# A change to a kernel

A Trainium2 kernel in raw Bass. Each change is traced through the code before it is run; then its result is given, and at the end why.

## The inputs

From the reference program:

~~~python
kernel_name = 'mk_adaln_d2_jaxref_r8_5e7a4c'
~~~

The reference program's inputs, by name, type and shape:

~~~text
L0_attn_x: float32 [8, 512, 128]
L0_attn_Wq: float32 [128, 1024]
L0_attn_Wk: float32 [128, 256]
L0_attn_Wv: float32 [128, 256]
L0_attn_Wo: float32 [1024, 128]
L0_ffn_w_gate: float32 [352, 128]
L0_ffn_w_up: float32 [352, 128]
L0_ffn_w_down: float32 [128, 352]
L0_c: float32 [8, 128]
L0_wmod: float32 [128, 768]
L1_attn_Wq: float32 [128, 128]
L1_attn_bq: float32 [128]
L1_attn_Wk: float32 [128, 128]
L1_attn_bk: float32 [128]
L1_attn_Wv: float32 [128, 128]
L1_attn_bv: float32 [128]
L1_attn_Wo: float32 [128, 128]
L1_attn_bo: float32 [128]
L1_attn_rel_bias_table: float32 [32, 16]
L1_attn_grep_W: float32 [8, 8]
L1_attn_grep_b: float32 [8]
L1_attn_grep_a: float32 [1, 16, 1, 1]
L1_ffn_w_gate: float32 [352, 128]
L1_ffn_w_up: float32 [352, 128]
L1_ffn_w_down: float32 [128, 352]
L1_c: float32 [8, 128]
L1_wmod: float32 [128, 768]
~~~

## The kernel

This version passes the check below. Parts that the changes do not touch are left out, as marked.

~~~python
from contextlib import ExitStack
import numpy as np
import concourse.bass as bass
from concourse import mybir
F32 = mybir.dt.float32
BF16 = mybir.dt.bfloat16
FP16 = mybir.dt.float16
I32 = mybir.dt.int32
ALU = mybir.AluOpType
ACT = mybir.ActivationFunctionType
X = mybir.AxisListType.X
B, L, D = 8, 512, 128
QT = L // 128
TILES = B * QT
H0, KV0, DH0 = 16, 4, 64
G0 = H0 // KV0
PAIRS = H0 // 2
LN_EPS = 1e-5
SHIFT = 1024.0
WSCALE = 1024.0
NR = 4
def modulation(nc, ctx, sb, c, wmod, out_t, out_bc, ident, tag):
    with ExitStack() as ex:
        def tsb(name, shape, dt=F32):
            return ex.enter_context(nc.sbuf_tensor(f"{tag}_{name}", shape, dt))
        def psb(name, shape, dt=F32):
            return ex.enter_context(nc.psum_tensor(f"{tag}_{name}", shape, dt))
# ... lines 28 to 37 left out
        pT = psb("pT", [D, 512])
        pM = psb("pM", [128, 2, 512])
# ... lines 40 to 47 left out
        def _(act):
            act.wait_ge(loaded, 32)
            nc.scalar.activation(e_sb[:], c_sb[:], ACT.Exp, scale=-1.0).then_inc(exped, 1)
# ... lines 51 to 69 left out
        def _(dve):
# ... lines 71 to 78 left out
            nc.vector.tensor_tensor(s_sb[:], c_sb[:], e_sb[:], ALU.mult).then_inc(silu_ok, 1)
# ... lines 80 to 87 left out
            for g in (0, 3):
                link(nc.vector.tensor_scalar(sgn[:], out_bc[:, :, g, :], 0.0, 2.0, ALU.is_ge, ALU.mult))
# ... lines 90 to 92 left out
                link(nc.vector.scalar_tensor_tensor(out=out_bc[:, :, g, :], in0=sgn[:], scalar=-1.0,
                                                    in1=mag[:], op0=ALU.add, op1=ALU.mult))
FIRST, LAST = -7, 66
LOOP_FROM, PERIOD, ROUNDS = 3, 16, 3
def pipeline():
    steps = {}
    for s in range(FIRST, LAST + 1):
        def pair(p):
            return 0 <= p < B * PAIRS
        def seq(off):
            b, r = divmod(s - off, 8)
# ... lines 104 to 134 stand in the diff
            slots[7].append(("LN", b, 2))
        if (b := seq(-6)) is not None:
            slots[4].append(("HT", b))
# ... lines 138 to 151 stand in the diff
    steps = pipeline()
    job, rope = {}, {}
    for s in range(FIRST, LAST + 1):
        for it in steps[s]:
            if it[0] in ("A", "K", "B", "M", "O", "V", "HT", "W"):
                job[it] = len(job)
            if it[0] in ("RS", "KS"):
                rope[it[1:]] = len(rope)
    ropes_in_order = list(rope)
    JOBS16 = job[("O", LOOP_FROM - 2 + PERIOD)] - job[("O", LOOP_FROM - 2)]
    ROPE16 = rope[(LOOP_FROM + 3 + PERIOD,)] - rope[(LOOP_FROM + 3,)]
    assert JOBS16 % 2 == 0 and ROPE16 % 2 == 0
    with ExitStack() as ex:
        def sb(name, shape, dt=F32):
            return ex.enter_context(nc.sbuf_tensor(f"a0_{name}", shape, dt))
        def psb(name, shape, dt=F32):
            return ex.enter_context(nc.psum_tensor(f"a0_{name}", shape, dt))
        def sem(name):
            return ex.enter_context(nc.semaphore(f"a0_{name}"))
        wq_hi = sb("wq_hi", [D, 2, H0 * DH0], FP16)
        wq_lo = sb("wq_lo", [D, 2, H0 * DH0], FP16)
        wk_hi = sb("wk_hi", [D, 2, KV0 * DH0], FP16)
        wk_lo = sb("wk_lo", [D, 2, KV0 * DH0], FP16)
# ... lines 175 to 182 stand in the diff
        stats = sb("stats", [128, QT, 6])
        mv = sb("mv", [128, QT, 2])
        veps = sb("veps", [128, QT])
        rstd = sb("rstd", [128, QT])
        xhat = sb("xhat", [128, QT, D])
# ... lines 188 to 195 stand in the diff
        qq = sb("qq", [128, 4, 2, 2, L], FP16)
        q_hl, q_hm = qq[:, :, 0, :, :], qq[0:DH0 + 1, :, 1, :, :]
        kk = sb("kk", [128, 2, KV0, 3, L], FP16)
        k_l1 = sb("k_l1", [DH0 + 1, 2, KV0, L], FP16)
        v_hi = sb("v_hi", [128, 2, QT, KV0, 66], FP16)
        v_lo = sb("v_lo", [128, 2, QT, KV0, DH0], FP16)
        nmx = sb("nmx", [128, 2, 8])
        nmx16 = sb("nmx16", [128, 2, 8], FP16)
        nmT = sb("nmT", [8, 2, 128], FP16)
        probs = sb("probs", [128, 2, QT, 2, L])
        wq = probs[:, 0, 0, :, :].rearrange("p h l -> p (h l)")
        wk = probs[:, 0, 1, 0, 0:KV0 * DH0]
        wv = probs[:, 0, 1, 0, KV0 * DH0:2 * KV0 * DH0]
        p_lo = sb("p_lo", [128, 2, QT, 2, L], FP16)
        rsum = sb("rsum", [128, 2, QT])
# ... lines 211 to 219 stand in the diff
        free = [sem("free0"), sem("free1")]
        ln_stat, ln_agg, ln_eps, ln_rstd, ln_done = (sem(n) for n in ("lnst", "lnag", "lnep", "lnrs", "lnx"))
        ht_done, v_hi_done, v_done = sem("ht"), sem("vhi"), sem("vd")
        rope_mul, rope_sum, rope_hi, rope_lo = sem("rmul"), sem("rsum"), sem("rhi"), sem("rlo")
        q_sent = [sem(f"qsent{k}") for k in range(4)]
        k_sent = [sem("ksent0"), sem("ksent1")]
        mx_done, mx16_done, mT_done = sem("mx"), sem("mx16"), sem("mT")
        m_sent = [sem("msent0"), sem("msent1")]
        s_done, exp_done, lo_pool, lo_dve = sem("sdone"), sem("edone"), sem("lop"), sem("lod")
# ... lines 229 to 237 stand in the diff
            def wait(self, s, value, per_turn):
                if self.i is not None:
                    self.eng.wait_ge(s, self.i * per_turn + value)
                elif value > 0:
                    self.eng.wait_ge(s, value)
            def pairs(self, s, count, per_pair):
                self.wait(s, count * per_pair, PERIOD * per_pair)
            def seqs(self, s, count, per_seq):
                self.wait(s, count * per_seq, 2 * per_seq)
            def jobs(self, s2, n, more):
                self.wait(s2[n % 2], n // 2 + more, JOBS16 // 2)
            def earlier(self, n, m):
                if n % 2 != m % 2:
                    self.jobs(free, m, 1)
            def ropes(self, s, count, per):
                self.wait(s, count * per, ROPE16 * per)
            def q_rows(self, p):
                self.wait(q_sent[p % 4], (p // 4 + 1) * 64, PERIOD // 4 * 64)
            def k_rows(self, b, m):
                self.wait(k_sent[m], (b + 1) * 96, 2 * 96)
            def rows_of(self, r):
                if r >= 0:
                    key = ropes_in_order[r]
                    (self.q_rows if len(key) == 1 else self.k_rows)(*key)
            def seq_index(self, b):
                return b if self.i is None else self.i * 2 + b
        def run(eng, item):
# ... lines 265 to 267 left out
            with eng.Fori(0, ROUNDS) as i:
                t = Turn(eng, i)
                for s in range(LOOP_FROM, LOOP_FROM + PERIOD):
                    for it in steps[s]:
                        item(t, it)
            for s in range(LOOP_FROM + PERIOD * ROUNDS, LAST + 1):
                for it in steps[s]:
                    item(Turn(eng, None), it)
        def x_tile(t, b, qt):
            if t.i is None:
                return x_sb[:, QT * b + qt, :]
            return x_sb[:, bass.ds(t.i * (2 * QT) + (QT * b + qt), 1), :].rearrange("p a d -> p (a d)")
        def x_seq(t, b):
            if t.i is None:
                return x_sb[:, QT * b:QT * (b + 1), :]
            return x_sb[:, bass.ds(t.i * (2 * QT) + QT * b, QT), :]
        @block.sync
# ... lines 285 to 291 stand in the diff
                if kind == "RL":
                    p, r, sl = it[1], rope[it[1:]], it[1] % 4
                    t.ropes(rope_lo, r + 1, 1)
                    for h in range(2):
                        rows = slice(DH0 * h, DH0 * (h + 1))
                        sp.dma_start(qq[0:DH0, sl, :, h, :], rhi[rows, r % NR:r % NR + 1, :].to_broadcast([DH0, 2, L])
                                     ).then_inc(q_sent[p % 4], 16)
                        sp.dma_start(qq[DH0:128, sl, 0, h, :], rlo[rows, r % NR, :]).then_inc(q_sent[p % 4], 16)
                elif kind == "KL":
                    b, m = it[1:]
                    r, par = rope[it[1:]], it[1] % 2
                    t.ropes(rope_lo, r + 1, 1)
                    for h in range(2):
                        rows, g = slice(DH0 * h, DH0 * (h + 1)), 2 * m + h
                        hi = rhi[rows, r % NR:r % NR + 1, :].to_broadcast([DH0, 2, L])
                        sp.dma_start(kk[0:DH0, par, g, 0:2, :], hi).then_inc(k_sent[m], 16)
                        sp.dma_start(kk[DH0:128, par, g, 0:3:2, :], hi).then_inc(k_sent[m], 16)
                        sp.dma_start(k_l1[0:DH0, par, g, :], rlo[rows, r % NR, :]).then_inc(k_sent[m], 16)
                elif kind == "M":
                    p = it[1]
                    t.jobs(free, job[it], 1)
                    sp.dma_start(qq[DH0:DH0 + 1, p % 4, 1, :, :].rearrange("o h (a c) -> o (h a) c", c=128),
                                 nmT[:, p % 2, :]).then_inc(m_sent[p % 2], 16)
            run(sp, item)
        @block.tensor
        def _(pe):
            pe.wait_ge(loaded, 96)
            pe.wait_ge(ready, 7)
            pe.wait_ge(swapped, 1)
# ... lines 321 to 327 stand in the diff
                    b = it[1]
# ... lines 329 to 397 stand in the diff
                        hi = probs[:, p % 2, kt, h, :].bitcast(BF16)[:, qt * 256 + 1:(qt + 1) * 256:2]
                        lo = p_lo[:, p % 2, kt, h, qt * 128:(qt + 1) * 128]
                        nc.tensor.matmul(out, hi, v_hi[:, b % 2, kt, g, 0:65], start=(kt == 0), stop=False)
                        nc.tensor.matmul(out[:, 0:DH0], hi, v_lo[:, b % 2, kt, g, :], start=False, stop=False)
                        last = nc.tensor.matmul(out, lo, v_hi[:, b % 2, kt, g, 0:65], start=False, stop=(kt == QT - 1))
                    if qt == QT - 1:
                        last.then_inc(o_done, 1)
                elif kind == "O":
                    p = it[1]
                    t.pairs(on_done, p + 1, 2)
                    for qt in range(QT):
                        last = nc.tensor.transpose(bank[:, qt * 128:(qt + 1) * 128], o_n[:, p % 2, qt, :], ident[:])
                elif kind == "W":
                    b = it[1]
                    t.earlier(n, job[("O", PAIRS * b + PAIRS - 1)])
                    for qt in range(QT):
                        for j in range(PAIRS):
                            last = nc.tensor.matmul(bank[:, qt * D:(qt + 1) * D], oT[:, j, qt * 128:(qt + 1) * 128],
                                                    wo[:, j, :], start=(j == 0), stop=(j == PAIRS - 1))
                if n is not None:
                    last.then_inc(full[n % 2], 1)
            run(pe, item)
        @block.scalar
        def _(act):
            act.wait_ge(loaded, 96)
            nc.scalar.activation(ident16[:], ident[:], ACT.Copy).then_inc(ready, 1)
            for whole, hi in ((wq, wq_hi[:, 0, :]), (wk, wk_hi[:, 0, :]), (wv, wv_hi[:])):
                nc.scalar.activation(hi, whole, ACT.Copy, scale=WSCALE).then_inc(w_hi_done, 1)
            def item(t, it):
# ... lines 427 to 433 stand in the diff
                    bi = t.seq_index(b)
                    col = (lambda k: modT[:, k, b:b + 1]) if t.i is None else (lambda k: modT[:, k, bass.ds(bi, 1)])
                    t.seqs(ht_done, b, 1)
# ... lines 437 to 452 stand in the diff
                    t.ropes(rope_sum, r + 1, 1)
                    t.rows_of(r - NR)
# ... lines 455 to 461 stand in the diff
                                         scale=1.0 / SHIFT).then_inc(mx16_done, 1)
                elif kind == "M":
                    p = it[1]
                    t.wait(m_sent[p % 2], p // 2 * 16, PERIOD // 2 * 16)
                    nc.scalar.activation(nmT[:, p % 2, :], bank[0:8, 0:64].bitcast(FP16),
                                         ACT.Copy).then_inc(free[n % 2], 1)
                elif kind == "O":
                    p = it[1]
                    b, j = divmod(p, PAIRS)
                    nc.scalar.activation(oT[:, j, :], bank, ACT.Copy).then_inc(free[n % 2], 1)
            run(act, item)
        @block.vector
        def _(dve):
            n_link = [0]
            nc.vector.memset(k_l1[DH0:DH0 + 1, :, :, :], SHIFT).then_inc(ready, 1)
            nc.vector.memset(v_hi[:, :, :, :, DH0:DH0 + 1], 1.0).then_inc(ready, 1)
            nc.vector.memset(kk[DH0:128, :, :, 1, :], 0.0).then_inc(ready, 1)
            nc.vector.memset(kk[0:DH0, :, :, 2, :], 0.0).then_inc(ready, 1)
            dve.wait_ge(loaded, 96)
            dve.wait_ge(w_hi_done, 3)
            for whole, hi, lo in ((wq, wq_hi[:, 0, :], wq_lo[:, 0, :]), (wk, wk_hi[:, 0, :], wk_lo[:, 0, :]),
                                  (wv, wv_hi[:], wv_lo[:])):
                nc.vector.scalar_tensor_tensor(out=lo, in0=whole, scalar=WSCALE, in1=hi, op0=ALU.mult,
                                               op1=ALU.subtract)
            nc.vector.drain()
            for w, heads in ((wq_hi, H0), (wq_lo, H0), (wk_hi, KV0), (wk_lo, KV0)):
# ... lines 488 to 491 left out
            def item(t, it):
                kind = it[0]
                n = job.get(it)
                if kind == "LN" and it[2] == 0:
                    b = it[1]
                    for qt in range(QT):
                        last = nc.vector.bn_stats(stats[:, qt, :], x_tile(t, b, qt))
                    nc.vector.drain()
                    for qt in range(QT):
                        last = nc.vector.bn_aggr(mv[:, qt, :], stats[:, qt, :])
                    last.then_inc(ln_agg, 1)
                elif kind == "LN" and it[2] == 2:
                    b = it[1]
                    t.seqs(ln_rstd, b + 1, 1)
                    if b >= 1:
                        t.jobs(full, job[("HT", b - 1)], 1)
                    for qt in range(QT):
# ... lines 509 to 541 stand in the diff
                elif kind == "D" and it[3] == QT - 1:
                    p, h, _ = it[1:]
                    t.wait(o_done, 2 * p + h + 1, 2 * PERIOD)
                    out = ps_o[:, h, 0:QT * 65].rearrange("p (a c) -> p a c", c=65)
                    nc.vector.reciprocal(rsum[:, h, :], out[:, :, DH0]).then_inc(o_rec, 1)
                    t.wait(o_rec, 2 * p + h + 1, 2 * PERIOD)
                    nc.vector.tensor_tensor(o_n[:, p % 2, :, h * DH0:(h + 1) * DH0], out[:, :, 0:DH0],
                                            rsum[:, h, :].unsqueeze(2).to_broadcast([128, QT, DH0]),
                                            ALU.mult).then_inc(on_done, 1)
                elif kind == "W":
                    b = it[1]
# ... lines 553 to 559 stand in the diff
        def _(pool):
            nc.gpsimd.memset(eps[:], LN_EPS).then_inc(ready, 1)
            nc.gpsimd.memset(half[:], -0.5).then_inc(ready, 1)
            pool.wait_ge(ready, 7)
            def item(t, it):
                kind = it[0]
                if kind == "LN" and it[2] == 1:
                    b = it[1]
                    t.seqs(ln_agg, b + 1, 1)
                    nc.gpsimd.tensor_tensor(veps[:], mv[:, :, 1], eps[:], ALU.add).then_inc(ln_eps, 1)
                    t.seqs(ln_eps, b + 1, 1)
                    nc.gpsimd.tensor_tensor(rstd[:], veps[:], half[:], ALU.pow).then_inc(ln_rstd, 1)
# ... lines 572 to 580 stand in the diff
                    t.ropes(rope_hi, r + 1, 1)
                    nc.gpsimd.tensor_tensor(rlo[:, r % NR, :], rot[:, r % 2, :], rhi[:, r % NR, :],
                                            ALU.subtract).then_inc(rope_lo, 1)
                elif kind == "HL":
                    b = it[1]
# ... lines 586 to 594 stand in the diff
                elif kind == "W":
                    b = it[1]
                    t.jobs(free, job[it], 1)
                    nc.gpsimd.tensor_tensor(x_seq(t, b), x_seq(t, b), yg[:], ALU.add).then_inc(x_done, 1)
            run(pool, item)
BLK = 16
INNER = 352
KB, NB = D // BLK, INNER // BLK
# ... lines 603 to 609 left out
def fp4_scales(eng, x, amax, scale, rinv):
    eng.tensor_reduce(amax, x, axis=X, op=ALU.max, apply_absolute_value=True)
    eng.drain()
    eng.tensor_scalar(scale, amax, 1.0 / 6.0, TINY, ALU.mult, ALU.max)
# ... lines 614 to 616 left out
    eng.tensor_scalar(rinv, amax, TIE_DOWN, None, ALU.mult)
    eng.drain()
def ffn_weights(nc, ex, ident, dram, tag, w_gu, w_dn):
    with ExitStack() as e2:
# ... lines 621 to 630 left out
        def _(sp):
            sp.wait_ge(zeroed, 1)
            for a, name in ((0, "w_gate"), (1, "w_up")):
                sp.dma_start(wf[:, 3 * a * D:(3 * a + 2) * D].rearrange("p (t k) -> p t k", k=D),
                             dram[name][0:256, :].rearrange("(t p) k -> p t k", p=128)).then_inc(loaded, 16)
                sp.dma_start(wf[0:96, (3 * a + 2) * D:(3 * a + 3) * D],
                             dram[name][256:INNER, :]).then_inc(loaded, 16)
            sp.dma_start(wf[:, 6 * D:], dram["w_down"]).then_inc(loaded, 16)
        @block.vector
        def _(dve):
# ... lines 641 to 644 left out
            nc.vector.tensor_tensor(wr[:], w[:], sc[:, 2, :].unsqueeze(2).to_broadcast([128, n, BLK]), ALU.mult)
# ... lines 646 to 648 left out
            nc.vector.tensor_scalar(wm[:], wm[:], MAGIC, MAGIC, ALU.mult, ALU.max)
# ... lines 650 to 652 left out
            nc.vector.tensor_tensor(wr[:], wr[:], wm[:], ALU.subtract)
            nc.vector.drain()
            nc.vector.tensor_tensor(w[:], wr[:], sc[:, 1, :].unsqueeze(2).to_broadcast([128, n, BLK]),
                                    ALU.mult).then_inc(quantized, 1)
        @block.tensor
        def _(pe):
            pe.wait_ge(quantized, 1)
            for a in range(2):
                for k, (k0, rows) in enumerate(K_TILES):
                    src = wf[0:rows, (3 * a + k) * D:(3 * a + k + 1) * D]
                    nc.tensor.transpose(pt[:, a, k0:k0 + rows], src, ident[0:rows, 0:rows])
            for k, (k0, rows) in enumerate(K_TILES):
# ... lines 665 to 668 left out
        def _(act):
# ... lines 670 to 672 left out
            for k, (k0, rows) in enumerate(K_TILES):
                nc.scalar.activation(w_dn[0:rows, k, :], pt[0:rows, 2, k * D:(k + 1) * D], ACT.Copy)
def ffn(nc, x_sb, mod_bc, ident, dram, tag):
    with ExitStack() as ex:
        def sb(name, shape, dt=F32):
            return ex.enter_context(nc.sbuf_tensor(f"{tag}_{name}", shape, dt))
        def psb(name, shape):
            return ex.enter_context(nc.psum_tensor(f"{tag}_{name}", shape, F32))
# ... lines 681 to 684 left out
        ffn_weights(nc, ex, ident, dram, tag, w_gu, w_dn)
# ... lines 686 to 706 left out
        yg = sb("yg", [128, QT, D])
        ps_h = psb("ps_h", [D, QT * 128])
        ps_gu = psb("ps_gu", [128, 2, 2, 512])
        ps_t = psb("ps_t", [128, 2, 512])
        ps_y = psb("ps_y", [128, QT, D])
# ... lines 712 to 720 left out
        def _(pe):
# ... lines 722 to 731 left out
            def turn(g, half):
# ... lines 733 to 735 left out
                for t in range(2):
                    n0 = (2 * half + t) * INNER
                    for k, (k0, rows) in enumerate(K_TILES):
# ... lines 739 to 742 left out
            def down(g, half):
# ... lines 744 to 746 left out
                for t in range(2):
                    for k, (k0, rows) in enumerate(K_TILES):
# ... lines 749 to 802 left out
        def _(dve):
            def hidden(g, half):
                dve.wait_ge(sig_ok, 2 * g + half + 1)
                part = h2[:, 2 * half:2 * half + 2, :]
                nc.vector.tensor_tensor(part, sig[:], ps_gu[:, :, 0, 0:INNER], ALU.mult)
                nc.vector.drain()
                nc.vector.tensor_tensor(part, part, ps_gu[:, :, 1, 0:INNER], ALU.mult).then_inc(gu_read, 1)
            def scaled(x, r, s, n):
                nc.vector.tensor_reduce(s[:, 0, :], x, axis=X, op=ALU.max, apply_absolute_value=True)
                nc.vector.drain()
                nc.vector.tensor_scalar(s[:, 1, :], s[:, 0, :], -1.0 / 6.0, -TINY, ALU.mult, ALU.min)
# ... lines 814 to 816 left out
                nc.vector.tensor_scalar(s[:, 2, :], s[:, 0, :], -TIE_DOWN, None, ALU.mult)
                nc.vector.drain()
                return nc.vector.tensor_tensor(r[:], x, s[:, 2, :].unsqueeze(2).to_broadcast([128, n, BLK]), ALU.mult)
            def negated_round(r, c):
# ... lines 821 to 824 left out
                return nc.vector.scalar_tensor_tensor(out=rf, in0=cf, scalar=LIFT, in1=rf, op0=ALU.add,
                                                      op1=ALU.subtract)
            for i in STEPS:
                if has(i):
                    hidden(i, 0)
                if has(i + 1):
                    g = i + 1
                    dve.wait_ge(xhat_ok, QT * (g + 1))
                    nc.vector.tensor_tensor(h[:], xhat[:], mod_bc[:, g:g + 1, 2, :].to_broadcast([128, QT, D]), ALU.mult)
# ... lines 834 to 857 left out
                if has(i - 1):
# ... lines 859 to 861 left out
                    nc.vector.tensor_tensor(yg[:], ps_y[:], mod_bc[:, g:g + 1, 3, :].to_broadcast([128, QT, D]),
                                            ALU.mult).then_inc(y_read, 1)
                    nc.vector.drain()
                    nc.vector.tensor_tensor(x, x, yg[:], ALU.add)
# ... lines 866 to 869 left out
        def _(pool):
# ... lines 871 to 874 left out
            for i in STEPS:
                if has(i - 1):
# ... lines 877 to 880 left out
                    nc.gpsimd.tensor_tensor(q2[:], r2[:], s2[:, 1, :].unsqueeze(2).to_broadcast([128, QT * NB, BLK]),
                                            ALU.mult).then_inc(q2_ok, 1)
                if has(i + 1):
# ... lines 884 to 887 left out
                    nc.gpsimd.tensor_tensor(q1[:], r1[:], s1[:, 1, :].unsqueeze(2).to_broadcast([128, QT * KB, BLK]),
                                            ALU.mult).then_inc(q1_ok, 1)
                if has(i + 2):
# ... lines 891 to 893 left out
                    nc.gpsimd.tensor_tensor(negm[:], consts[:, 2, :], mv[:, :, 0], ALU.subtract)
# ... lines 895 to 899 left out
                    nc.gpsimd.tensor_tensor(shift[:], negm[:], rstd[:], ALU.mult).then_inc(rstd_ok, 1)
# ... lines 901 to 905 left out
def layer1_weights(nc, ex, mod_bc, ident, dram, tag, w_all, b_hl, wo_g, bo_hl, bias, grep_a):
    with ExitStack() as e2:
# ... lines 908 to 925 left out
        loaded, masked, turned, biased, b_hi_ok, lo_ok, moved = (
            e2.enter_context(nc.semaphore(f"{tag}_{n}"))
            for n in ("loaded", "masked", "turned", "biased", "bhi", "lo", "moved"))
# ... lines 929 to 932 left out
        def _(sp):
            loads = [(w[:, k, :], dram[n]) for k, n in enumerate(("wq", "wk", "wv", "wo"))]
            loads += [(mask[:], dram["mask"]), (bq[:], dram["bq"].rearrange("(p o) -> p o", o=1)),
                      (gb[:], dram["gb"].rearrange("(o n) -> o n", o=1)),
                      (table[:].rearrange("p n h -> p (n h)"),
                       dram["table"].rearrange("(o n) h -> o (n h)", o=1).to_broadcast([128, NBUCK * H1])),
# ... lines 939 to 961 left out
        def _(dve):
# ... lines 963 to 981 left out
            nc.vector.tensor_tensor(bo_lo[:], bo_g[:], bo_hl[0:1, :], ALU.subtract).then_inc(lo_ok, 1)
# ... lines 983 to 998 left out
def layer1_attention(nc, x_sb, modT, mod_bc, ident, dram):
    tag = "a1"
    with ExitStack() as ex:
        def sb(name, shape, dt=F32):
            return ex.enter_context(nc.sbuf_tensor(f"{tag}_{name}", shape, dt))
        def psb(name, shape):
            return ex.enter_context(nc.psum_tensor(f"{tag}_{name}", shape, F32))
# ... lines 1006 to 1046 left out
        free = [sem("free0"), sem("free1")]
# ... lines 1048 to 1050 left out
        job = {}
# ... lines 1052 to 1070 left out
        def wait_full(eng, *key):
            n = job[key]
            eng.wait_ge(full[n % 2], n // 2 + 1)
        def wait_free(eng, *key):
            n = job[key]
            if n >= 2:
                eng.wait_ge(free[n % 2], n // 2)
# ... lines 1078 to 1082 left out
        def _(pe):
            pe.wait_ge(ready, 1)
            def turn_in(r):
                pe.wait_ge(xhat_ok, B * (r + 1))
                for half in range(2):
# ... lines 1088 to 1091 left out
                    last.then_inc(full[job["HT", r, half] % 2], 1)
            def project(r, b):
# ... lines 1094 to 1098 left out
                nc.tensor.matmul(out, ones[:], b_hl[:, cols], start=False,
                                 stop=True).then_inc(full[job["KVG", r, b] % 2], 1)
            for r in range(-1, QT + 1):
# ... lines 1102 to 1105 left out
                if has(r - 1):
                    pe.wait_ge(on_ok, r)
                    for half in range(2):
# ... lines 1109 to 1112 left out
                        last.then_inc(full[job["OT", r - 1, half] % 2], 1)
# ... lines 1114 to 1116 left out
                if has(r - 1):
                    for half in range(2):
                        wait_free(pe, "Y", r - 1, half)
                        bank = bank_of("Y", r - 1, half)
                        turned_out = job["OT", r - 1, half]
                        pe.wait_ge(free[turned_out % 2], turned_out // 2 + 1)
# ... lines 1123 to 1127 left out
                        last.then_inc(full[job["Y", r - 1, half] % 2], 1)
# ... lines 1129 to 1148 left out
        def _(act):
# ... lines 1150 to 1157 left out
            def modulate(r):
                if r >= 1:
                    act.wait_ge(q_ok, r)
                for half in range(2):
# ... lines 1162 to 1168 left out
                    last.then_inc(free[job["HT", r, half] % 2], 1)
            def keep(r, b):
# ... lines 1171 to 1175 left out
                nc.scalar.activation(qkvg[:, r % 2, b, cols], bank_of("KVG", r, b)[:, 0:cols.stop - cols.start],
                                     ACT.Copy).then_inc(free[job["KVG", r, b] % 2], 1)
            for r in range(-1, QT + 1):
# ... lines 1179 to 1183 left out
                if has(r - 1):
                    if r >= 2:
                        wait_full(act, "Y", r - 2, 1)
                    for half in range(2):
                        wait_full(act, "OT", r - 1, half)
                        nc.scalar.activation(oT[:, half * HB:(half + 1) * HB, :].rearrange("p b n -> p (b n)"),
                                             bank_of("OT", r - 1, half), ACT.Copy
                                             ).then_inc(free[job["OT", r - 1, half] % 2], 1)
# ... lines 1192 to 1199 left out
                if has(r):
# ... lines 1201 to 1204 left out
                    nc.scalar.activation(ps_p[:], score[:, 0:HB, :, :], ACT.Exp).then_inc(prob_ok, 1)
                    nc.scalar.activation(prob[:], score[:, HB:B, :, :], ACT.Exp).then_inc(prob_ok, 1)
        @block.gpsimd
        def _(pool):
# ... lines 1209 to 1212 left out
            def spread(r):
# ... lines 1214 to 1221 left out
                nc.gpsimd.tensor_tensor(shift[:, r % 2, :], negm[:], rstd[:, r % 2, :], ALU.mult).then_inc(rstd_ok, 1)
# ... lines 1223 to 1225 left out
            for r in range(QT):
# ... lines 1227 to 1229 left out
                for t in range(HB, B):
                    nc.gpsimd.tensor_tensor(s_prod[:, t, :, :],
                                            qkvg[:, r % 2, t:t + 1, 0:D].to_broadcast([128, B, D]),
                                            qkvg[:, r % 2, :, D:2 * D], ALU.mult).then_inc(s_mul_pool, 1)
                pool.wait_ge(gate_ok, r + 1)
                nc.gpsimd.tensor_tensor(gbias[:], gate[:].unsqueeze(2).to_broadcast([128, B, B, H1]), bias[:],
                                        ALU.mult).then_inc(gbias_ok, 1)
# ... lines 1237 to 1239 left out
                for t in range(HB, B):
                    if r >= 1:
                        pool.wait_ge(p_sum, B * r)
                    nc.gpsimd.tensor_tensor(p_prod[:, t, :, :].rearrange("p s (h d) -> p s h d", d=DH1),
                                            prob[:, t - HB, :, :].unsqueeze(3).to_broadcast([128, B, H1, DH1]),
                                            qkvg[:, r % 2, :, 2 * D:3 * D].rearrange("p s (h d) -> p s h d", d=DH1),
                                            ALU.mult).then_inc(p_mul_pool, 1)
        @block.vector
        def _(dve):
# ... lines 1249 to 1258 left out
            def score_sum(t, per, n):
                s, value = (s_mul_dve, per * HB + t + 1) if t < HB else (s_mul_pool, per * HB + t - HB + 1)
                dve.wait_ge(s, value)
                nc.vector.tensor_reduce(score[:, t, :, :].rearrange("p s h -> p (s h)"),
                                        s_prod[:, t, :, :].rearrange("p s (h d) -> p (s h) d", d=DH1),
                                        axis=X, op=ALU.add).then_inc(s_sum, 1)
            def normalise_out(r):
# ... lines 1266 to 1268 left out
                nc.vector.tensor_tensor(o_n[:].rearrange("p t (h d) -> p t h d", d=DH1),
                                        ps_o[:].rearrange("p t (h d) -> p t h d", d=DH1),
                                        rden[:].unsqueeze(3).to_broadcast([128, B, H1, DH1]),
                                        ALU.mult).then_inc(on_ok, 1)
            def residual(r):
                for half in range(2):
                    wait_full(dve, "Y", r, half)
                    x = x_tiles(r, half * HB, (half + 1) * HB)
                    nc.vector.tensor_tensor(x, bank_of("Y", r, half).rearrange("p (b d) -> p b d", d=D), x,
                                            ALU.add).then_inc(free[job["Y", r, half] % 2], 1)
            statistics(0)
            statistics(1)
            for r in range(QT):
# ... lines 1282 to 1293 left out
                for k in range(HB):
                    nc.vector.tensor_tensor(s_prod[:, k, :, :], ps_q[:, k:k + 1, :].to_broadcast([128, B, D]),
                                            qkvg[:, r % 2, :, D:2 * D], ALU.mult).then_inc(s_mul_dve, 1)
# ... lines 1297 to 1313 left out
                nc.vector.tensor_tensor(score[:], score[:], mx[:].unsqueeze(2).to_broadcast([128, B, B, H1]),
                                        ALU.subtract).then_inc(score_ok, 1)
# ... lines 1316 to 1318 left out
                for k in range(HB):
                    if r >= 1:
                        dve.wait_ge(p_sum, B * (r - 1) + 2 * k + 1)
                    nc.vector.tensor_tensor(p_prod[:, k, :, :].rearrange("p s (h d) -> p s h d", d=DH1),
                                            ps_p[:, k, :, :].unsqueeze(3).to_broadcast([128, B, H1, DH1]),
                                            qkvg[:, r % 2, :, 2 * D:3 * D].rearrange("p s (h d) -> p s h d", d=DH1),
                                            ALU.mult).then_inc(p_mul_dve, 1)
# ... lines 1326 to 1334 left out
        def sb(name, shape, dt=F32):
            return ex.enter_context(nc.sbuf_tensor(name, shape, dt))
# ... lines 1337 to 1372 left out
def tables():
# ... lines 1374 to 1376 left out
    cos = np.tile(np.cos(emb).T, (2, 1)).astype(np.float32) / np.float32(WSCALE)
    sin = np.sin(emb).T.astype(np.float32) / np.float32(WSCALE)
    sin[:DH0 // 2] *= -1
    sin = np.tile(sin, (2, 1))
# ... lines 1381 to 1395 left out
~~~

## The check

Each version is built for the chip and then run in the instruction-level simulator with its race detector on. The run must end, and the outputs must be finite and agree with the reference within bounds. A version can fail by a data race, a semaphore race, a deadlock, NaN or inf, wrong values, a read of memory that it has not written, or a refusal by the build. The simulator fills memory that was never written with NaN and refuses most reads of bytes that still belong to an earlier tile. The race detector takes semaphore waits and drains, with what follows from them, as order. Queue order serves between TensorE's matmuls and transposes, except in the row-tile case below; on another engine it does not order a compute instruction's write after an earlier compute instruction's read, whatever the distance. It also counts as data races, when nothing orders them, two engines on one PSUM bank and 32-partition quadrant, reads included; two matmuls from different row tiles of one tiling mode into one bank and quadrant; and two Pool instructions in which different Q7 cores both read or both write the same 16 partitions, the cores being counted from each operand's start partition. A wait on an engine's compute instruction covers its earlier compute instructions. Most reads of SBUF or PSUM bytes last written under another tensor's name are refused, padding included.

## Change 1, to the kernel above

~~~diff
--- before.py
+++ after.py
@@ -104,31 +104,32 @@
             return b if r == 0 and 0 <= b < B else None
         slots = [[] for _ in range(8)]
         if pair(s):
-            for kt in range(QT):
-                slots[2 * kt].append(("C", s, kt))
+            for i in range(8):
+                slots[i].append(("C", s, i))
         if (b := seq(10)) is not None:
             slots[0].append(("W", b))
-        if pair(s + 1):
-            slots[0].append(("MX", s + 1))
-        if pair(s - 2):
-            slots[2].append(("O", s - 2))
+        if pair(s + 2):
+            for i in range(4):
+                slots[2 * i].append(("B", s + 2, i))
         if pair(s + 3):
-            slots[1].append(("A", s + 3, 0))
-            slots[2].append(("A", s + 3, 1))
+            slots[1].append(("A", s + 3))
             slots[3].append(("RS", s + 3))
             slots[4].append(("RH", s + 3))
             slots[5].append(("RL", s + 3))
         if pair(s + 1):
-            slots[3].append(("M", s + 1))
-        if pair(s + 2):
-            for i in range(8):
-                slots[i].append(("B", s + 2, i))
+            slots[2].append(("MX", s + 1))
+            slots[4].append(("M", s + 1))
+        if pair(s - 2):
+            slots[3].append(("O", s - 2))
         if pair(s - 1):
-            for n, k in enumerate((2, 3, 4, 5, 6, 6, 7, 7)):
-                slots[k].append(("D", s - 1, n // 4, n % 4))
+            slots[0].append(("L", s - 1, 7))
+            for n, k in enumerate((0, 1, 2, 3, 4, 5)):
+                slots[k].append(("D", s - 1, (n + 2) // 4, (n + 2) % 4))
         if pair(s):
-            for n, k in enumerate((1, 1, 3, 3, 5, 5, 7, 7)):
-                slots[k].append(("L", s, n // 2, n % 2))
+            for n in range(2):
+                slots[6 + n].append(("D", s, 0, n))
+            for i in range(7):
+                slots[i + 1].append(("L", s, i))
         if (b := seq(-7)) is not None:
             slots[5].append(("LN", b, 0))
             slots[6].append(("LN", b, 1))
@@ -138,14 +139,12 @@
             slots[5].append(("HL", b))
         if (b := seq(-5)) is not None:
             for m in range(2):
-                slots[3 + m].append(("K", b, m, 0))
-                slots[3 + m].append(("K", b, m, 1))
-                slots[5 + m].append(("KS", b, m))
-                slots[6 + m].append(("KH", b, m))
-                slots[7].append(("KL", b, m))
+                slots[2 + 3 * m].append(("K", b, m))
+                slots[4 + 2 * m].append(("KS", b, m))
+                slots[5 + 2 * m].append(("KH", b, m))
+                slots[6 + m].append(("KL", b, m))
         if (b := seq(-4)) is not None:
-            slots[5].append(("V", b, 0))
-            slots[6].append(("V", b, 1))
+            slots[5].append(("V", b))
         steps[s] = [it for sl in slots for it in sl]
     return steps
 def layer0_attention(nc, x_sb, modT, mod_bc, ident, dram):
@@ -175,8 +174,7 @@
         wv_hi = sb("wv_hi", [D, KV0 * DH0], FP16)
         wv_lo = sb("wv_lo", [D, KV0 * DH0], FP16)
         wo = sb("wo", [128, PAIRS, D])
-        cos = sb("cos", [128, L])
-        sin = sb("sin", [128, L])
+        cossin = sb("cossin", [128, 2, L])
         ident16 = sb("ident16", [128, 128], FP16)
         half = sb("half", [128, QT])
         eps = sb("eps", [128, QT])
@@ -188,8 +186,7 @@
         hT = sb("hT", [D, L])
         hT_hi = sb("hT_hi", [D, 2, L], FP16)
         hT_lo = sb("hT_lo", [D, 2, L], FP16)
-        rc = sb("rc", [128, 2, L])
-        rs = sb("rs", [128, 2, L])
+        rcs = sb("rcs", [128, 2, 2, L])
         rot = sb("rot", [128, 2, L])
         rhi = sb("rhi", [128, NR, L], FP16)
         rlo = sb("rlo", [128, NR, L], FP16)
@@ -211,9 +208,9 @@
         o_n = sb("o_n", [128, 2, QT, 128])
         oT = sb("oT", [128, PAIRS, L])
         yg = sb("yg", [128, QT, D])
-        ps_s = psb("ps_s", [128, 2, 2, L])
+        ps_s = psb("ps_s", [128, 2, L])
         ps_o = psb("ps_o", [128, 2, 512])
-        ps_m = psb("ps_m", [128, 2, 512])
+        ps_m = psb("ps_m", [128, 2, 2, 512])
         loaded, ready = sem("loaded"), sem("ready")
         swapped, w_hi_done = sem("swapped"), sem("whi")
         full = [sem("full0"), sem("full1")]
@@ -229,9 +226,8 @@
         o_done, o_rec, on_done, oT_done, wo_done, yg_done, x_done = (
             sem(n) for n in ("od", "orec", "ond", "otd", "wod", "ygd", "xd"))
         block = ex.enter_context(nc.Block())
-        LO_ENGINE = ["pool"] * 6 + ["dve"] * 2
-        N_DVE = LO_ENGINE.count("dve")
-        N_POOL = 8 - N_DVE
+        LO_DVE, LO_POOL = (2, 6), (0, 1, 3, 4, 5, 7)
+        N_DVE, N_POOL = len(LO_DVE), len(LO_POOL)
         class Turn:
             def __init__(self, eng, i):
                 self.eng, self.i = eng, i
@@ -285,7 +281,7 @@
         def _(sp):
             for dst, src in ((wq, dram["wq"]), (wk, dram["wk"]), (wv, dram["wv"]),
                              (wo[:], dram["wo"].rearrange("(j p) n -> p j n", p=128)),
-                             (cos[:], dram["cos"]), (sin[:], dram["sin"])):
+                             (cossin[:, 0, :], dram["cos"]), (cossin[:, 1, :], dram["sin"])):
                 sp.dma_start(dst, src).then_inc(loaded, 16)
             def item(t, it):
                 kind = it[0]
@@ -321,7 +317,7 @@
             def item(t, it):
                 kind = it[0]
                 n = job.get(it)
-                bank = ps_m[:, n % 2, :] if n is not None else None
+                bank = ps_m[:, n % 2, 0, :] if n is not None else None
                 if n is not None:
                     t.jobs(free, n, 0)
                 if kind == "HT":
@@ -329,69 +325,63 @@
                     t.seqs(ln_done, b + 1, QT)
                     for qt in range(QT):
                         last = nc.tensor.transpose(bank[:, qt * 128:(qt + 1) * 128], xhat[:, qt, :], ident[:])
-                elif kind == "A":
-                    p, swap = it[1:]
-                    b, j = divmod(p, PAIRS)
+                elif kind in ("A", "K"):
+                    b, j = divmod(it[1], PAIRS) if kind == "A" else it[1:]
+                    w_hi, w_lo = (wq_hi, wq_lo) if kind == "A" else (wk_hi, wk_lo)
                     t.seqs(ht_done, b + 1, 1)
-                    hi, lo = (w[:, swap, j * 128:(j + 1) * 128] for w in (wq_hi, wq_lo))
-                    nc.tensor.matmul(bank, hi, hT_hi[:, b % 2, :], start=True, stop=False)
-                    nc.tensor.matmul(bank, hi, hT_lo[:, b % 2, :], start=False, stop=False)
-                    last = nc.tensor.matmul(bank, lo, hT_hi[:, b % 2, :], start=False, stop=True)
-                elif kind == "K":
-                    b, m, swap = it[1:]
-                    t.seqs(ht_done, b + 1, 1)
-                    hi, lo = (w[:, swap, m * 128:(m + 1) * 128] for w in (wk_hi, wk_lo))
-                    nc.tensor.matmul(bank, hi, hT_hi[:, b % 2, :], start=True, stop=False)
-                    nc.tensor.matmul(bank, hi, hT_lo[:, b % 2, :], start=False, stop=False)
-                    last = nc.tensor.matmul(bank, lo, hT_hi[:, b % 2, :], start=False, stop=True)
+                    for swap in range(2):
+                        out = ps_m[:, n % 2, swap, :]
+                        hi, lo = (w[:, swap, j * 128:(j + 1) * 128] for w in (w_hi, w_lo))
+                        nc.tensor.matmul(out, hi, hT_hi[:, b % 2, :], start=True, stop=False)
+                        nc.tensor.matmul(out, hi, hT_lo[:, b % 2, :], start=False, stop=False)
+                        last = nc.tensor.matmul(out, lo, hT_hi[:, b % 2, :], start=False, stop=True)
                 elif kind == "V":
-                    b, v = it[1:]
-                    for k in range(2):
-                        qt = 2 * v + k
+                    b = it[1]
+                    for qt in range(QT):
                         hi, lo = (w[:, b % 2, qt * 128:(qt + 1) * 128] for w in (hT_hi, hT_lo))
-                        part = bank[:, k * 256:(k + 1) * 256]
+                        part = ps_m[:, n % 2, qt // 2, qt % 2 * 256:(qt % 2 + 1) * 256]
                         nc.tensor.matmul(part, hi, wv_hi[:], start=True, stop=False)
                         nc.tensor.matmul(part, hi, wv_lo[:], start=False, stop=False)
                         last = nc.tensor.matmul(part, lo, wv_hi[:], start=False, stop=True)
                 elif kind == "B":
                     p, i = it[1:]
                     b, j = divmod(p, PAIRS)
-                    h, qt = divmod(i, QT)
                     r = rope[(p,)]
                     if i == 0:
                         t.ropes(rope_hi, r + 1, 1)
                         if j == 0:
                             for m in range(2):
                                 t.k_rows(b, m)
-                    last = nc.tensor.matmul(bank, rhi[:, r % NR, qt * 128:(qt + 1) * 128],
-                                            kk[:, b % 2, 2 * j // G0, 1 + h, :], start=True, stop=True)
+                    for k in range(2):
+                        h, qt = divmod(2 * i + k, QT)
+                        last = nc.tensor.matmul(ps_m[:, n % 2, k, :], rhi[:, r % NR, qt * 128:(qt + 1) * 128],
+                                                kk[:, b % 2, 2 * j // G0, 1 + h, :], start=True, stop=True)
                 elif kind == "M":
                     p = it[1]
                     t.pairs(mx16_done, p + 1, 1)
                     last = nc.tensor.transpose(bank[0:8, 0:64].bitcast(FP16), nmx16[:, p % 2, :], ident16[:])
                 elif kind == "C":
-                    p, kt = it[1:]
+                    p, i = it[1:]
+                    h, kt = divmod(i, QT)
                     b, j = divmod(p, PAIRS)
                     g = 2 * j // G0
-                    if kt == 0:
+                    if i == 0:
                         t.q_rows(p)
                         t.wait(m_sent[p % 2], (p // 2 + 1) * 16, PERIOD // 2 * 16)
-                    t.wait(exp_done, 4 * p + kt - 1, 4 * PERIOD)
-                    for h in range(2):
-                        nc.tensor.matmul(ps_s[:, kt % 2, h, :], kk[:, b % 2, g, 0, kt * 128:(kt + 1) * 128],
-                                         q_hl[:, p % 4, h, :], start=True, stop=False)
-                        last = nc.tensor.matmul(ps_s[:, kt % 2, h, :], k_l1[:, b % 2, g, kt * 128:(kt + 1) * 128],
-                                                q_hm[:, p % 4, h, :], start=False, stop=True)
-                    last.then_inc(s_done, 1)
+                    t.wait(exp_done, 8 * p + i - 1, 8 * PERIOD)
+                    nc.tensor.matmul(ps_s[:, i % 2, :], kk[:, b % 2, g, 0, kt * 128:(kt + 1) * 128],
+                                     q_hl[:, p % 4, h, :], start=True, stop=False)
+                    nc.tensor.matmul(ps_s[:, i % 2, :], k_l1[:, b % 2, g, kt * 128:(kt + 1) * 128],
+                                     q_hm[:, p % 4, h, :], start=False, stop=True).then_inc(s_done, 1)
                 elif kind == "D":
                     p, h, qt = it[1:]
                     b, j = divmod(p, PAIRS)
                     g = 2 * j // G0
                     if h == 0 and qt == 0:
-                        t.pairs(lo_pool, p + 1, N_POOL)
-                        t.pairs(lo_dve, p + 1, N_DVE)
-                        t.jobs(free, job[("V", b, 1)], 1)
+                        t.jobs(free, job[("V", b)], 1)
                     if qt == 0:
+                        t.wait(lo_pool, p * N_POOL + sum(i < QT * (h + 1) for i in LO_POOL), N_POOL * PERIOD)
+                        t.wait(lo_dve, p * N_DVE + sum(i < QT * (h + 1) for i in LO_DVE), N_DVE * PERIOD)
                         t.wait(on_done, 2 * (p - 1) + h + 1, 2 * PERIOD)
                     out = ps_o[:, h, qt * 65:qt * 65 + 65]
                     for kt in range(QT):
@@ -427,7 +417,7 @@
                 kind = it[0]
                 n = job.get(it)
                 if kind in ("HT", "V", "M", "O"):
-                    bank = ps_m[:, n % 2, :]
+                    bank = ps_m[:, n % 2, 0, :]
                     t.jobs(full, n, 1)
                 if kind == "HT":
                     b = it[1]
@@ -437,16 +427,17 @@
                     nc.scalar.activation(hT_hi[:, b % 2, :], bank, ACT.Identity, bias=col(0), scale=col(1))
                     nc.scalar.activation(hT[:], bank, ACT.Identity, bias=col(0), scale=col(1)).then_inc(free[n % 2], 1)
                 elif kind == "V":
-                    b, v = it[1:]
-                    nc.scalar.activation(v_hi[:, b % 2, 2 * v:2 * v + 2, :, 0:DH0],
-                                         bank.rearrange("p (a g d) -> p a g d", a=2, d=DH0),
+                    b = it[1]
+                    nc.scalar.activation(v_hi[:, b % 2, :, :, 0:DH0],
+                                         ps_m[:, n % 2, :, :].rearrange("p a (c g d) -> p (a c) g d", c=2, d=DH0),
                                          ACT.Copy, scale=1.0 / WSCALE).then_inc(v_hi_done, 1)
                 elif kind == "C":
-                    p, kt = it[1:]
-                    t.wait(s_done, 4 * p + kt + 1, 4 * PERIOD)
+                    p, i = it[1:]
+                    h, kt = divmod(i, QT)
+                    t.wait(s_done, 8 * p + i + 1, 8 * PERIOD)
                     if kt == 0:
-                        t.pairs(o_done, p - 1, 2)
-                    nc.scalar.activation(probs[:, p % 2, kt, :, :], ps_s[:, kt % 2, :, :], ACT.Exp,
+                        t.wait(o_done, 2 * (p - 2) + h + 1, 2 * PERIOD)
+                    nc.scalar.activation(probs[:, p % 2, kt, h, :], ps_s[:, i % 2, :], ACT.Exp,
                                          scale=DH0 ** -0.5).then_inc(exp_done, 1)
                 elif kind in ("RH", "KH"):
                     r = rope[it[1:]]
@@ -455,7 +446,7 @@
                     nc.scalar.activation(rhi[:, r % NR, :], rot[:, r % 2, :], ACT.Copy).then_inc(rope_hi, 1)
                 elif kind == "MX":
                     p = it[1]
-                    t.jobs(free, job[("B", p, 7)], 1)
+                    t.jobs(free, job[("B", p, 3)], 1)
                     if p >= 2:
                         t.jobs(full, job[("M", p - 2)], 1)
                     nc.scalar.activation(nmx16[:, p % 2, :], nmx[:, p % 2, :], ACT.Copy,
@@ -509,33 +500,30 @@
                         nc.vector.tensor_scalar(xhat[:, qt, :], x_tile(t, b, qt), mv[:, qt, 0:1], rstd[:, qt:qt + 1],
                                                 ALU.subtract, ALU.mult).then_inc(ln_done, 1)
                 elif kind in ("A", "K"):
-                    swap = it[-1]
-                    r = rope[it[1:-1]]
+                    r = rope[it[1:]]
                     t.jobs(full, n, 1)
-                    if swap == 0:
-                        t.ropes(rope_sum, r - 1, 1)
-                    nc.vector.tensor_tensor((rs if swap else rc)[:, r % 2, :], ps_m[:, n % 2, :],
-                                            (sin if swap else cos)[:], ALU.mult).then_inc(free[n % 2], 1)
+                    t.ropes(rope_sum, r - 1, 1)
+                    nc.vector.tensor_tensor(rcs[:, r % 2, :, :], ps_m[:, n % 2, :, :], cossin[:],
+                                            ALU.mult).then_inc(free[n % 2], 1)
                 elif kind == "V":
-                    b, v = it[1:]
-                    t.wait(v_hi_done, 2 * b + v + 1, 4)
-                    for k in range(2):
-                        last = nc.vector.scalar_tensor_tensor(
-                            out=v_lo[:, b % 2, 2 * v + k, :, :],
-                            in0=ps_m[:, n % 2, k * 256:(k + 1) * 256].rearrange("p (g d) -> p g d", d=DH0),
-                            scalar=1.0 / WSCALE, in1=v_hi[:, b % 2, 2 * v + k, :, 0:DH0],
-                            op0=ALU.mult, op1=ALU.subtract)
-                    last.then_inc(free[n % 2], 1)
+                    b = it[1]
+                    t.wait(v_hi_done, b + 1, 2)
+                    nc.vector.scalar_tensor_tensor(
+                        out=v_lo[:, b % 2, :, :, :],
+                        in0=ps_m[:, n % 2, :, :].rearrange("p a (c g d) -> p (a c) g d", c=2, d=DH0),
+                        scalar=1.0 / WSCALE, in1=v_hi[:, b % 2, :, :, 0:DH0],
+                        op0=ALU.mult, op1=ALU.subtract).then_inc(free[n % 2], 1)
                 elif kind == "B":
                     p, i = it[1:]
                     if i == 0:
                         t.pairs(mx16_done, p - 1, 1)
                     t.jobs(full, n, 1)
-                    nc.vector.tensor_reduce(nmx[:, p % 2, i:i + 1], ps_m[:, n % 2, :], axis=X, op=ALU.max,
+                    nc.vector.tensor_reduce(nmx[:, p % 2, 2 * i:2 * i + 2], ps_m[:, n % 2, :, :], axis=X, op=ALU.max,
                                             negate=True).then_inc(free[n % 2], 1)
-                elif kind == "L" and LO_ENGINE[2 * it[2] + it[3]] == "dve":
-                    p, kt, h = it[1:]
-                    t.wait(exp_done, 4 * p + kt + 1, 4 * PERIOD)
+                elif kind == "L" and it[2] in LO_DVE:
+                    p, i = it[1:]
+                    h, kt = divmod(i, QT)
+                    t.wait(exp_done, 8 * p + i + 1, 8 * PERIOD)
                     pr = probs[:, p % 2, kt, h, :]
                     nc.vector.tensor_tensor(p_lo[:, p % 2, kt, h, :], pr, pr.bitcast(BF16)[:, 1:2 * L:2],
                                             ALU.subtract).then_inc(lo_dve, 1)
@@ -553,7 +541,7 @@
                     t.jobs(full, n, 1)
                     bi = t.seq_index(b)
                     ga = mod_bc[:, b:b + 1, 0, :] if t.i is None else mod_bc[:, bass.ds(bi, 1), 0, :]
-                    nc.vector.tensor_tensor(yg[:], ps_m[:, n % 2, :].rearrange("p (a d) -> p a d", d=D),
+                    nc.vector.tensor_tensor(yg[:], ps_m[:, n % 2, 0, :].rearrange("p (a d) -> p a d", d=D),
                                             ga.to_broadcast([128, QT, D]), ALU.mult).then_inc(free[n % 2], 1)
             run(dve, item)
         @block.gpsimd
@@ -572,9 +560,9 @@
                 elif kind in ("RS", "KS"):
                     key = it[1:]
                     r = rope[key]
-                    t.jobs(free, job[("A" if kind == "RS" else "K",) + key + (1,)], 1)
+                    t.jobs(free, job[("A" if kind == "RS" else "K",) + key], 1)
                     t.ropes(rope_lo, r - 1, 1)
-                    nc.gpsimd.tensor_tensor(rot[:, r % 2, :], rc[:, r % 2, :], rs[:, r % 2, :],
+                    nc.gpsimd.tensor_tensor(rot[:, r % 2, :], rcs[:, r % 2, 0, :], rcs[:, r % 2, 1, :],
                                             ALU.add).then_inc(rope_sum, 1)
                 elif kind in ("RL", "KL"):
                     r = rope[it[1:]]
@@ -586,9 +574,10 @@
                     t.jobs(free, job[("HT", b)], 1)
                     nc.gpsimd.tensor_tensor(hT_lo[:, b % 2, :], hT[:], hT_hi[:, b % 2, :],
                                             ALU.subtract).then_inc(ht_done, 1)
-                elif kind == "L" and LO_ENGINE[2 * it[2] + it[3]] == "pool":
-                    p, kt, h = it[1:]
-                    t.wait(exp_done, 4 * p + kt + 1, 4 * PERIOD)
+                elif kind == "L" and it[2] in LO_POOL:
+                    p, i = it[1:]
+                    h, kt = divmod(i, QT)
+                    t.wait(exp_done, 8 * p + i + 1, 8 * PERIOD)
                     pr = probs[:, p % 2, kt, h, :]
                     nc.gpsimd.tensor_tensor(p_lo[:, p % 2, kt, h, :], pr, pr.bitcast(BF16)[:, 1:2 * L:2],
                                             ALU.subtract).then_inc(lo_pool, 1)
~~~

### Trace

1. Hunks in order.
 - `pipeline`: C becomes 8 items (p, i). B becomes 4 items, A/K/V one job each. D starts in step p at slot 6, and L is one item per i, with L 7 in the next step.
 - SBUF: `cos`+`sin` become `cossin`; `rc`+`rs` become `rcs`.
 - PSUM: `ps_s` shrinks to [128,2,512], `ps_m` grows to [128,2,2,512].
 - `LO_DVE`, `LO_POOL` replace `LO_ENGINE`.
 - SP: the two table loads change target.
 - PE: A/K fill both halves of a bank pair; V, B and C change banks; D's lo waits become per head.
 - ACT: V, C, MX. DVE: A/K, V, B, L, W. Pool: RS/KS and L.

2. Space and new names. PSUM was 4+2+2 banks and is now 2+2+4, still 8. SBUF sizes are equal (`cossin` 2·L, `rcs` 4·L). `cossin` is written by two DMAs; six DMAs still give `loaded` 96, which DVE awaits. `rcs` is written by DVE before Pool reads it.

3. Slot order for step s.
 - 0: C0, W, B0, L(s-1,7), D(s-1,0,2).
 - 1: C1, A(s+3), D(0,3), L0.
 - 2: C2, B1, MX(s+1), D(1,0), L1, K0.
 - 3: C3, RS, O(s-2), D(1,1), L2.
 - 4: C4, B2, RH, M(s+1), D(1,2), L3, HT, KS0.
 - 5: C5, RL, D(1,3), L4, LN0, HL, KH0, K1, V.
 - 6: C6, B3, D(s,0,0), L5, LN1, KL0, KS1.
 - 7: C7, D(s,0,1), L6, LN2, KH1, KL1.
 All engines walk this one list, so a wait is safe from deadlock if its producer stands earlier.

4. Job arithmetic. Jobs per step: A, four B, M, O = 7. Sixteen steps give 112, plus two sequences of K,K,V,HT,W = 10, so JOBS16 = 122, even, 61 per parity. ROPE16 = 16+4 = 20, divisible by NR. Each job increments `full` once (PE) and `free` once: A/K/B/V/W by DVE, HT/M/O by ACT. PE waits `free[n%2] >= n//2`, so job n+2's increments cannot precede job n's, and each value has one meaning.

5. Do job references from the prologue shift by exactly 122? `job[("V", 0)]` is at step -4, V 2 at step 12. Missing in that window: B 5, M 2, O 5, W 1 = 13, so V2 = V0+109. In turn 1, D at p=19 waits for job V0+122 = V2+13, of the other parity. That job falls in step 14, before step 19, so no deadlock. PE issued V2+2 earlier only after seeing V2 freed, so V2 is covered. M(2) at step 1 is one short of a full window (W at step 2), so MX 20 waits for job M(18)+1, which is B(19,3) in step 17; `full` there covers the earlier M. B(4,3) and HT(1), at step 2, shift by exactly 122. These close.

6. Score banks. C waits `8 * p + i - 1`: for p=0,i=2 one exp, the one that read bank 0; for p=5,i=0 it is 39, covering global index 38, the last user of bank 0. ACT waits `8 * p + i + 1`. The last, p=63,i=7, needs 510 then 512. Each bank is written after its reader, and PE's other bank is disjoint.

7. Does exp overwrite `probs[:, p % 2]` too early? ACT waits `2 * (p - 2) + h + 1` on `o_done` at kt 0. D(p-2,h) itself waited for all lo parts of that head: for h=0 pool 6p+3, dve 2p+1; for h=1 pool 6p+6, dve 2p+2. Those match i in (0,1,3) and (2), then all. So PE, Pool and DVE reads are done. For p=0,1 the value is ≤0 and no wait is needed. `p_lo` is overwritten only after exp, so the same chain holds. The producer D(p-2,1,3) is step p-1 slot 5, before C(p,4).

8. Early D. D(p,0,0) in slot 6 needs L0..L3 (slots 1..4), V, and `on_done` 2(p-1)+1, made by DVE D(p-1,0,3) in slot 1. D(p,1,0), step p+1 slot 2, needs L(p,7), slot 0. Groups of the four qt in one `ps_o` bank run one after another; a later start clears bits, not finished data, as the Trainium skill's PSUM page states.
 `o_n[:, p % 2]` is rewritten by DVE D(p+2) in step p+3 slot 1 after `o_done`; PE's O(p) was in step p+2 slot 3, and PE completes matmuls in order. `rsum` reuse is ordered through D's wait on `on_done`.

9. Rope chain. In a K step from step 3 on, ropes are RS r, KS0 r+1, KS1 r+2. DVE K1 waits `rope_sum` through index r, slot 3 before slot 5. KS1 waits `rope_lo` through r, RL in slot 5 before 6. KL0 needs KH0, slot 5.
 Is `rhi[r%4]` overwritten while PE B still reads it? With K between, r+4 is RS(p+2): its RH is at step p-1 slot 4, B(p,3) at step p-2 slot 6. RH depends through RS, `free` and DVE on `full` of A(p+2), issued by PE after B(p,3). Ordered. For r = RS(p-1), r+4 is RS(p+1) at step p-2, against B(p-1) in step p-3: same chain. `qq[p%4]` against C(p-4,7): RL(p) hangs on A(p) in step p-3, after it.

10. A/K and B operands. DVE `tensor_tensor` has one PSUM input, `ps_m[:, n % 2, :, :]`, and `cossin` in SBUF. B reduces [128,2,512] to columns 2i, 2i+1, with column 4h+qt since `divmod(2 * i + k, QT)`; i=0 gives (0,0),(0,1), i=3 gives (1,2),(1,3). MX waits `free` of B 3; DVE's earlier reductions are covered. nmx reuse waits MX(p-2).

11. V. qt 0..3 land at banks 0,0,1,1, columns 0 or 256; the view `(a c)` recovers qt. ACT writes `v_hi`, DVE waits `v_hi_done` b+1 with 2 per turn, then frees. Does the one-instruction `scalar_tensor_tensor` exceed its dimensions? `v_hi` steps are 264, 66, 1 and 264 = 4·66, so (qt,g) folds to 16 steps of 66; PSUM input and `v_lo` are contiguous. Old `v_hi[b%2]` readers, D up to step 8b-8, precede V's `full` in step 8b-4.

12. Remaining. HT, M, O and W use half 0 of the same pair, so the job rule covers them. K and V overwrite `kk` and v buffers after PE's earlier reads, through `full`. The weights aliased in `probs` are read by DVE before its drain and `swapped`, which PE awaits before any score. Lines around DVE's W are left out but the change only touches its bank index.

13. No fault was found. The riskiest new access is D in the same step as its exp; it is closed by the per-head `lo_pool`/`lo_dve` waits and `o_done` per head. The residual doubt is the builder's treatment of the wider V operand. The forecast is a pass.

Verdict before the run: it passes the check (chance of passing: 86 in 100).

### Result

The version passed the check. It also gave the right result on a Trainium2 chip.

## Why change 1 passed

A near version failed with a data race:

~~~text
RaceCondition: Single-core race (core 0)
READ(a0_rot) without proper synchronization with prior op WRITE(a0_rot) which is Pool instruction #56, but this READ is only synchronized with Pool instructions through #55.
Prior Instruction I-9468 :  PL TensorTensor wait:S[a0_rlo]>=R[Pool_tmp_9465] out=[dt.float32@a0_rot_set:[[1024, 128], [1, 512]]] in=[dt.float32@a0_rcs_set:[[2048, 128], [1, 512]], dt.float32@a0_rcs_set+512:[[2048, 128], [1, 512]]] op=AluOpType.add  update:S[a0_rsum]++1
[cut]
~~~

From that version to this one:

~~~diff
--- before.py
+++ after.py
@@ -116,5 +116,5 @@
             slots[3].append(("RS", s + 3))
             slots[4].append(("RH", s + 3))
-            slots[7].append(("RL", s + 3))
+            slots[5].append(("RL", s + 3))
         if pair(s + 1):
             slots[2].append(("MX", s + 1))
~~~

The easiest break is the two-slot buffer `rot` in a step that also carries keys. KS1 (rope index r+2) rewrites the slot of RS (index r). Its only guard is `t.ropes(rope_lo, r - 1, 1)`, a bare count, so it protects that slot only if index r's RL is among the counted subtractions.

In this version `slots[5].append(("RL", s + 3))` puts RL before KL0 and KS1, both in slot 6. At step 3 the indices are 8, 9 and 10: KS1 waits for `rope_lo` 9, and RL(8) supplies the ninth.

The near version had RL in slot 7. KL0 then supplies the ninth count, so KS1 passes and overwrites `rot` slot 0 before RL reads it. The message fits: the prior write is a Pool add into `a0_rot` at offset 0, waiting on `a0_rlo` and raising `a0_rsum`. The cut hides the reader. It is likely Pool's RL: KL0, KS1 and RL are adjacent on Pool, and KS1's wait on `rope_lo` orders KL0 but not KS1 itself.

The deciding rule comes from the code: a counted wait names an item only while increments keep index order. What the near version does on a chip was not run.

The trace in hindsight. The forecast was right. Step 9 decided it: "KS1 waits `rope_lo` through r, RL in slot 5 before 6". It did not spell out that RL must also precede KL0, which raises the same semaphore, though step 3's list shows it. Step 13 named early D as riskiest; the near run broke at `rot` instead.

Recounted: JOBS16 112+10 = 122, V2 = V0+109, waits 510 and 512, lo counts 6p+3 and 2p+1, banks 2+2+4. One remark is false: step 12 says that the lines around DVE's W are left out, but the diff prints them; its conclusion, that only the bank index changes there, holds.

Step 12's `swapped` argument rests partly on left-out lines. The pass settles step 13's doubt: the builder takes the wider V operand.

To carry over. When items sharing one counting semaphore are moved between schedule slots, check that their increments still occur in index order, because a wait on the count can otherwise be met by a later item while the buffer's real reader has not run.
